# A change to a kernel

A Trainium2 kernel in raw Bass. Each change is traced through the code before it is run; then its result is given, and at the end why.

## The inputs

From the reference program:

~~~python
kernel_name = 'mk_adaln_d2_jaxref_r8_429ca6'
~~~

The reference program's inputs, by name, type and shape:

~~~text
L0_attn_x: float32 [32, 256, 128]
L0_attn_w_q: float32 [128, 128]
L0_attn_w_k: float32 [128, 128]
L0_attn_w_v: float32 [128, 128]
L0_attn_g_q: float32 [8]
L0_attn_g_k: float32 [8]
L0_attn_w_o: float32 [128, 128]
L0_attn_b_o: float32 [128]
L0_attn_gamma: float32 [128]
L0_attn_beta: float32 [128]
L0_ffn_controller: float32 [128, 32, 4]
L0_ffn_f1: float32 [128, 32, 4, 32]
L0_ffn_bias: float32 [32, 4, 32]
L0_ffn_f2: float32 [32, 4, 32, 128]
L0_c: float32 [32, 128]
L0_wmod: float32 [128, 768]
L1_attn_Wq: float32 [128, 128]
L1_attn_bq: float32 [128]
L1_attn_Wk: float32 [128, 128]
L1_attn_bk: float32 [128]
L1_attn_Wv: float32 [128, 128]
L1_attn_bv: float32 [128]
L1_attn_Wo: float32 [128, 128]
L1_attn_bo: float32 [128]
L1_ffn_w1_w: float32 [512, 128]
L1_ffn_w1_s: float32 [512]
L1_ffn_w2_w: float32 [512, 128]
L1_ffn_w2_s: float32 [512]
L1_ffn_h1_w: float32 [512, 512]
L1_ffn_h1_s: float32 [512]
L1_ffn_h2_w: float32 [512, 512]
L1_ffn_h2_s: float32 [512]
L1_ffn_w3_w: float32 [128, 512]
L1_ffn_w3_s: float32 [128]
L1_c: float32 [32, 128]
L1_wmod: float32 [128, 768]
~~~

## The kernel

This version passes the check below. Parts that the changes do not touch are left out, as marked.

~~~python
from contextlib import ExitStack
import numpy as np
import concourse.bass as bass
from concourse import mybir
F32 = mybir.dt.float32
F32R = mybir.dt.float32r
F16 = mybir.dt.float16
BF16 = mybir.dt.bfloat16
I32 = mybir.dt.int32
ALU = mybir.AluOpType
ACT = mybir.ActivationFunctionType
AX = mybir.AxisListType
P = 128
B = 32
T = 256
D = 128
TT = T // P
H = 16
HD = D // H
G = 4
MOD = 6 * D
LN_EPS = 1e-5
CHUNKS = 8
UNIT = 257
UNIT_PAD = 260
ROW_CA0, ROW_SA0, ROW_GA0, ROW_GABO0, ROW_CB0, ROW_SB0, ROW_GB0, ROW_GA1, ROW_GABO1 = range(9)
ROWS = 9
SA, CA, GA, SB, CB, GB = range(6)
NORM_FLOOR = 1e-24
SPLIT_SCALE = 64.0
COLLAPSE, SHARPNESS = 0.27, 15.0
RSQRT_MAGIC = float(0x5F3759DF)
RSQRT_STEPS = 9
RSQRT_LEAD = 0.375
def bf16_parts(row):
    parts = np.zeros((P, row.size), np.float32)
    for i in range(3):
        left = row - parts.sum(axis=0, dtype=np.float32)
        parts[i] = (left.view(np.uint32) & np.uint32(0xFFFF0000)).view(np.float32)
    return parts
def wait(eng, sem, n):
# ... lines 42 to 47 stand in the diff
    with eng.Fori(0, pair_count) as i:
        step(i * 2 + pair_first, pair_first % 2)
        step(i * 2 + (pair_first + 1), (pair_first + 1) % 2)
    for b in range(pair_first + 2 * pair_count, last + 1):
        step(b, b % 2)
def setup_phase(nc, ctx, dram, sbuf, psum):
    def sem(name):
        return dram["semaphores"].enter_context(nc.semaphore(name))
    cond_loaded, wmod_loaded = sem("cond_loaded"), sem("wmod_loaded")
    weights_loaded, tanh_ready, silu_step = sem("weights_loaded"), sem("tanh_ready"), sem("silu_step")
    mod_psum, rows_step, rows_ready, table_stored = sem("mod_psum"), sem("rows_step"), sem("rows_ready"), sem("table_stored")
    cond = ctx.enter_context(nc.sbuf_tensor("cond", [P, 2, B], F32))
    cond_tanh = ctx.enter_context(nc.sbuf_tensor("cond_tanh", [P, 2, B], F32))
    cond_twice = ctx.enter_context(nc.sbuf_tensor("cond_twice", [P, 2, B], F32))
    cond_silu = ctx.enter_context(nc.sbuf_tensor("cond_silu", [P, 2, B], F32))
    wmod = ctx.enter_context(nc.sbuf_tensor("wmod", [P, 2, MOD], F32))
    bo_rows = ctx.enter_context(nc.sbuf_tensor("bo_rows", [B, 2, D], F32))
    rows = ctx.enter_context(nc.sbuf_tensor("rows", [B, ROWS, D], F32))
    sign = ctx.enter_context(nc.sbuf_tensor("sign", [B, 3, D], F32))
    size = ctx.enter_context(nc.sbuf_tensor("size", [B, 3, D], F32))
    minus = ctx.enter_context(nc.sbuf_tensor("minus", [B, 3, D], F32))
    col_minus = ctx.enter_context(nc.sbuf_tensor("col_minus", [P, B], F32))
    col_sign = ctx.enter_context(nc.sbuf_tensor("col_sign", [P, B], F32))
    col_size = ctx.enter_context(nc.sbuf_tensor("col_size", [P, B], F32))
    modcol = sbuf["modcol"]
    mod_ps = psum[0:B, 0:4 * 512].rearrange("b (l n) -> b l n", l=2)
    col_ps = psum[:, 4 * 512:4 * 512 + 5 * B].rearrange("p (j b) -> p j b", j=5)
    cols = [CA, SA, CB, SB, GB]
    with nc.Block() as block:
        @block.sync
        def _(sp):
            for layer in range(2):
                sp.dma_start(cond[:, layer, :], dram["condT"][layer]).then_inc(cond_loaded, 16)
            for layer in range(2):
                sp.dma_start(wmod[:, layer, :], dram["wmod"][layer]).then_inc(wmod_loaded, 16)
                sp.dma_start(bo_rows[:, layer, :], dram["bo"][layer].partition_broadcast(B)).then_inc(wmod_loaded, 16)
            for dst, src in dram["loads"]:
                sp.dma_start(dst, src).then_inc(weights_loaded, 16)
            sp.wait_ge(rows_ready, 1)
            sp.dma_start(dram["table"], rows[:, :, :]).then_inc(table_stored, 16)
            sp.wait_ge(table_stored, 16)
            sp.wait_ge(weights_loaded, 16 * len(dram["loads"]))
        @block.scalar
        def _(act):
            act.wait_ge(cond_loaded, 32)
            nc.scalar.activation(cond_tanh[:, :, :], cond[:, :, :], ACT.Tanh, scale=0.5).then_inc(tanh_ready, 1)
        @block.tensor
        def _(pe):
            pe.wait_ge(silu_step, 2)
            pe.wait_ge(wmod_loaded, 64)
            for layer in range(2):
                for n0, n in ((0, 512), (512, MOD - 512)):
                    nc.tensor.matmul(mod_ps[:, layer, n0:n0 + n], cond_silu[:, layer, :],
                                     wmod[:, layer, n0:n0 + n], start=True, stop=True)
            for j, part in enumerate(cols):
                last = nc.tensor.matmul(col_ps[:, j, :], wmod[:, 1, part * D:(part + 1) * D],
                                        cond_silu[:, 1, :], start=True, stop=True)
            last.then_inc(mod_psum, 1)
        @block.gpsimd
        def _(pool):
            for what, value in dram["fills"]:
                last = nc.gpsimd.memset(what, value)
        @block.vector
        def _(dve):
            dve.wait_ge(tanh_ready, 1)
            nc.vector.scalar_tensor_tensor(out=cond_twice[:, :, :], in0=cond_tanh[:, :, :], scalar=1.0,
                                           in1=cond[:, :, :], op0=ALU.add, op1=ALU.mult).then_inc(silu_step, 1)
            dve.wait_ge(silu_step, 1)
            nc.vector.tensor_scalar(cond_silu[:, :, :], cond_twice[:, :, :], 0.5, None, ALU.mult).then_inc(silu_step, 1)
            dve.wait_ge(mod_psum, 1)
            dve.wait_ge(wmod_loaded, 64)
            def part(layer, which):
                return mod_ps[:, layer, which * D:(which + 1) * D]
            gates = ((0, GA), (0, GB), (1, GA))
            for row, layer, which, plus in ((ROW_CA0, 0, CA, 1.0), (ROW_SA0, 0, SA, 0.0),
                                            (ROW_CB0, 0, CB, 1.0), (ROW_SB0, 0, SB, 0.0)):
                nc.vector.tensor_scalar(rows[:, row, :], part(layer, which), plus, None, ALU.add)
            for j, plus in ((0, 1.0), (1, 0.0), (2, 1.0), (3, 0.0)):
                nc.vector.tensor_scalar(modcol[:, j, :], col_ps[:, j, :], plus, None, ALU.add)
            for n, (layer, which) in enumerate(gates):
# ... lines 128 to 147 left out
def attention_0(nc, ctx, dram, sbuf, psum):
# ... lines 149 to 153 left out
    def sb(name, shape, dt=F32):
        return ctx.enter_context(nc.sbuf_tensor("a0_" + name, shape, dt))
    X, ident, ident16 = sbuf["X"], sbuf["ident"], sbuf["ident16"]
# ... lines 157 to 180 left out
    SC = [psum[:, 1024 * i:1024 * (i + 1)] for i in range(2)]
    PO = psum[:, 2048:2048 + UNIT]
    PT, PQ = psum[:, 2560:3072], psum[:, 3072:3584]
# ... lines 184 to 218 left out
    with nc.Block() as block:
        @block.sync
        def _(sp):
# ... lines 222 to 241 left out
            for dst, src in dram["experts_loads"]:
                sp.dma_start(dst, src).then_inc(dram["experts_loaded"], 16)
            stepped(sp, 0, B - 1, 4, 12, step)
        @block.tensor
        def _(pe):
# ... lines 247 to 271 left out
            def turn_keys(n, p):
# ... lines 273 to 275 left out
                for t in range(TT):
                    for g in range(G):
                        last = nc.tensor.transpose(PT16[:, g * T + t * P:g * T + (t + 1) * P],
                                                   stack[p][:, 1, t * H + G * g:t * H + G * (g + 1), :, :].rearrange("p h s d -> p (h s d)"),
                                                   ident16[:, :])
                last.then_inc(kstack_psum, 1)
            def turn_queries(n, p):
                pe.wait_ge(kT_done, n + 1)
                for t in range(TT):
                    for g in range(G):
                        last = nc.tensor.transpose(PT16[:, g * T + t * P:g * T + (t + 1) * P],
                                                   stack[p][:, 0, t * H + G * g:t * H + G * (g + 1), :, :].rearrange("p h s d -> p (h s d)"),
                                                   ident16[:, :])
# ... lines 289 to 356 left out
        def _(act):
# ... lines 358 to 361 left out
            def gate(n, p):
# ... lines 363 to 372 left out
                nc.scalar.activation(gate_q[p][:, :, :].rearrange("p t (v d) -> p (t v) d", d=HD),
                                     gate_tanh[:, 0, :, :].rearrange("p t v -> p (t v)").unsqueeze(2).broadcast_to([P, TT * H, HD]),
# ... lines 375 to 397 left out
        def _(pool):
# ... lines 399 to 405 left out
            def modulate(n, p):
# ... lines 407 to 409 left out
                nc.gpsimd.tensor_tensor(scaled[:, :, :], xhat[:, :, :],
                                        mod_norm[p][:, 0:1, :].broadcast_to([P, TT, D]), ALU.mult).then_inc(scaled_done, 1)
                pool.wait_ge(scaled_done, n + 1)
                wait(pool, turned, n)
                nc.gpsimd.tensor_tensor(h[:, :, :], scaled[:, :, :],
                                        mod_norm[p][:, 1:2, :].broadcast_to([P, TT, D]), ALU.add).then_inc(h_done, 1)
# ... lines 416 to 419 left out
            def gate_out(n, p):
# ... lines 421 to 424 left out
                nc.gpsimd.tensor_tensor(tiles(n), tiles(n), mod_gate[p][:, 1:2, :].broadcast_to([P, TT, D]),
# ... lines 426 to 436 left out
        def _(dve):
# ... lines 438 to 448 left out
            def standardise(n, src, dst, mom, rstd, rstd_done, done):
                dve.wait_ge(rstd_done, n + 1)
                for t in range(TT):
                    last = nc.vector.tensor_scalar(dst[:, t, :], src(t), mom[:, t, 0:1], rstd[:, t:t + 1], ALU.subtract, ALU.mult)
# ... lines 453 to 511 left out
            def scale(n):
                dve.wait_ge(newton, n * RSQRT_STEPS + RSQRT_STEPS)
                wait(dve, stacks_done, n)
                nc.vector.tensor_tensor(qkn[:, :, :, :].rearrange("p k t (h d) -> p t k h d", d=HD),
                                        PQ.rearrange("p (t k h d) -> p t k h d", t=TT, k=2, d=HD),
                                        rnorm[:, :].rearrange("p (t k h) -> p t k h", t=TT, k=2).unsqueeze(4).broadcast_to([P, TT, 2, H, HD]),
# ... lines 518 to 546 left out
            def values(n, p):
# ... lines 548 to 550 left out
                nc.vector.tensor_tensor(vdiag[p], PV.rearrange("p (a r d) -> p a r d", r=G, d=HD),
                                        gate_k[:, :].rearrange("p (a r) -> p a r", r=G).unsqueeze(3).broadcast_to([P, TT * G, G, HD]),
# ... lines 553 to 628 left out
    with nc.Block() as block:
        @block.gpsimd
        def _(pool):
# ... lines 632 to 635 left out
CB_ = 8
NCHUNK = B // CB_
CG = CB_ * T // GT
# ... lines 639 to 642 left out
def score_bound(nc, ctx, dram, sbuf, psum):
    def sem(name):
        return dram["semaphores"].enter_context(nc.semaphore("s1_" + name))
    def sb(name, shape, dt=F32):
        return ctx.enter_context(nc.sbuf_tensor("s1_" + name, shape, dt))
# ... lines 648 to 686 left out
def experts_0(nc, ctx, dram, sbuf, psum):
    def sem(name):
        return dram["semaphores"].enter_context(nc.semaphore("e_" + name))
    def sb(name, shape, dt=F32):
        return ctx.enter_context(nc.sbuf_tensor("e_" + name, shape, dt))
    X, ident, minus_half, eps = (sbuf[k] for k in ("X", "ident", "minus_half", "eps"))
    ctrl, f1, f2, bias, tie, first_row = sbuf["experts"]
    mod_norm = [sb(f"mod_norm{i}", [P, 2, D]) for i in range(HB)]
    gates = sb("gates", [P, CB_, D])
# ... lines 696 to 701 left out
    takenT = sb("takenT", [P, 2 * CB_, T])
    slots = [sb(f"slots{i}", [P, SLOTS * CG]) for i in range(2)]
    inner = [sb(f"inner{i}", [P, EB, CG]) for i in range(2)]
    relued = [sb(f"relued{i}", [P, EB, CG]) for i in range(ROUNDS)]
    givenT = [sb(f"givenT{i}", [P, TG, D]) for i in range(4)]
    delta = [sb(f"delta{i}", [P, TT, D]) for i in range(2)]
    unread = sb("unread", [P, 1])
    tie_parts, part_rows = sb("tie_parts", [P, GT], BF16), sb("part_rows", [P, P], BF16)
    sent = [s[:, :].rearrange("p (s g) -> p s g", g=CG) for s in slots]
    given = [s[:, :].rearrange("p (g s) -> p g s", s=SLOTS) for s in slots]
    bank = [psum[:, 512 * i:512 * (i + 1)] for i in range(8)]
    B_HT, B_TAKEN = bank[0][:, 0:T], bank[0][:, T:2 * T]
    B_SCORE, B_OUT = bank[1][:, 0:T], bank[1][:, T:2 * T]
    B_TURN, B_SLOTS = bank[2:4], bank[4:8]
    w_loaded, mod_loaded, gates_loaded, ties_ready = dram["experts_loaded"], sem("mod_loaded"), sem("gates_loaded"), sem("ties")
    half_psum = sem("half_psum")
    stats_done, moments_done, vareps_done, rstd_done, centred_done, h_done = map(
        sem, ("stats", "moments", "vareps", "rstd", "centred", "h"))
    turned, turned_done, logits_psum, best_done, takenT_done = map(
        sem, ("turned", "turned_done", "logits_psum", "best", "takenT"))
    sent_psum, sent_done, inner_psum, inner_done, relued_done = map(
        sem, ("sent_psum", "sent", "inner_psum", "inner", "relued"))
    given_psum = [sem(f"given_psum{half}") for half in range(2)]
    given_dve, given_act = map(sem, ("given_dve", "given_act"))
    turned_back, givenT_dve, givenT_act, out_psum, delta_done, x_done = map(
        sem, ("turned_back", "givenT_dve", "givenT_act", "out_psum", "delta", "x_done"))
    bound_squares, bound_sums, bound_vector, bound_done = score_bound(nc, ctx, dram, sbuf, psum)
    TB_ = CB_ * TT
    LAG = CB_ + 1
    STEPS = B + LAG + 1
    QUARTERS = range(4, 8)
    def front(n):
        return 0 <= n < B
    def back(i):
        u = i - LAG
        return divmod(u, CB_) if 0 <= u < B else (None, None)
    def handed_before_score(i):
        u = min(max(i - LAG, 0), B)
        return CB_ * (u // CB_) + 2 * max(0, u % CB_ - 4)
    HALVED = [i for i in range(STEPS) if front(i - 1) and back(i)[1] in (2, 3)]
    def second_banks(m, r, half):
        if m == NCHUNK - 1 and r % 2:
            return [bank[4], bank[5]] if half else [bank[0], bank[1]]
        return [bank[6], bank[7]] if half else [bank[2], bank[3]]
    def tiles(n):
        return X[:, n * TT:(n + 1) * TT, :]
    def rows_of(n, row, count):
        return dram["table"][n:n + 1, row:row + count, :].rearrange("o r d -> (o r d)").partition_broadcast(P)
    with nc.Block() as block:
        @block.sync
        def _(sp):
            def load(n):
                wait(sp, mod_loaded, 16 * n)
                wait(sp, h_done, n - HB + 1)
                sp.dma_start(mod_norm[n % HB][:, :, :], rows_of(n, ROW_CB0, 2)).then_inc(mod_loaded, 16)
            def load_gates(m):
                wait(sp, delta_done, m * CB_)
                for j in range(CB_):
                    sp.dma_start(gates[:, j, :], rows_of(m * CB_ + j, ROW_GB0, 1)).then_inc(gates_loaded, 16)
            for n in range(HB):
                load(n)
            load_gates(0)
            for n in range(HB, B):
                if n % CB_ == 0 and n >= 3 * CB_:
                    load_gates(n // CB_ - 2)
                load(n)
            for m in range(NCHUNK - 2, NCHUNK):
                load_gates(m)
        @block.tensor
        def _(pe):
            def turn(i):
                wait(pe, turned_done, i)
                if front(i):
                    wait(pe, h_done, i + 1)
                    for t in range(TT):
                        last = nc.tensor.transpose(B_HT[:, t * P:(t + 1) * P], h[i % HB][:, t, :], ident[:, :])
                if front(i - 1):
                    wait(pe, takenT_done, i)
                    for t in range(TT):
                        last = nc.tensor.transpose(B_TAKEN[:, t * P:(t + 1) * P], takenT[:, (i - 1) % (2 * CB_), t * P:(t + 1) * P],
                                                   ident[:, :])
                last.then_inc(turned, 1)
            def score(i):
# ... lines 785 to 790 stand in the diff
            def send(i):
                wait(pe, turned_done, i + 1)
                wait(pe, sent_done, i - 1)
                wait(pe, given_act, max(0, (i - LAG - 4) // CB_ + 1) * ROUNDS)
                n = i - 1
                for t in range(TT):
                    for g in range(TG):
                        rows = slice(GT * g, GT * (g + 1))
                        last = nc.tensor.matmul(B_SLOTS[g][:, t * SLOTS:(t + 1) * SLOTS], h[n % HB][rows, t, :],
                                                hT_taken[i % 2][rows, T + t * SLOTS:T + (t + 1) * SLOTS], start=True, stop=True)
                last.then_inc(sent_psum, 1)
            def send_half(i, half):
                wait(pe, turned_done, i + 1)
                wait(pe, sent_done, i - 1)
                if half == 1:
                    wait(pe, half_psum, HALVED.index(i) + 1)
                n = i - 1
                for t in range(TT):
                    for b in range(2):
                        rows = slice(GT * (2 * half + b), GT * (2 * half + b + 1))
                        cols = slice(half * T + t * SLOTS, half * T + (t + 1) * SLOTS)
                        last = nc.tensor.matmul(B_SLOTS[b][:, cols], h[n % HB][rows, t, :],
                                                hT_taken[i % 2][rows, T + t * SLOTS:T + (t + 1) * SLOTS], start=True, stop=True)
                last.then_inc(half_psum if half == 0 else sent_psum, 1)
            def first_matrices(m, r):
                wait(pe, sent_done, (m + 1) * CB_)
                if r < 2:
                    wait(pe, givenT_dve, m * (TB_ // 2))
                    wait(pe, givenT_act, m * (TB_ // 2))
                else:
                    wait(pe, inner_done, m * ROUNDS + (r - 1))
                for e in range(EB):
                    for s in range(NS_):
                        slot = s * NE + r * EB + e
                        last = nc.tensor.matmul(B_TURN[r % 2][NF * s:NF * (s + 1), e * CG:(e + 1) * CG], f1[:, slot, :],
                                                sent[m % 2][:, slot, :], start=True, stop=True)
                last.then_inc(inner_psum, 1)
            def second_matrices(i, m, r):
                wait(pe, relued_done, m * ROUNDS + (r + 1))
                if m == NCHUNK - 1:
                    wait(pe, bound_done, 1)
                alone = m == NCHUNK - 1
                for half in range(2):
                    if alone and r == 1 and half == 0:
                        wait(pe, turned_done, B + 1)
                        wait(pe, takenT_done, B)
                        wait(pe, delta_done, m * CB_)
                    if alone and r == 1 and half == 1:
                        wait(pe, sent_done, B)
                    if r == 0 and half == 0:
                        wait(pe, inner_done, (m + 1) * ROUNDS)
                    if r == 0 and half == 1:
                        wait(pe, sent_done, min(i - 1, B))
                    wait(pe, (given_dve, given_act)[half], m * ROUNDS + (r - 1 if alone else r))
                    for e in range(EB):
                        for b in range(2):
                            rows = slice(NF * (2 * half + b), NF * (2 * half + b + 1))
                            last = nc.tensor.matmul(second_banks(m, r, half)[b][:, e * CG:(e + 1) * CG], f2[rows, r * EB + e, :],
                                                    relued[r][rows, e, :], start=True, stop=True)
                    last.then_inc(given_psum[half], 1)
            def turn_back(m, q):
                if q < 2:
                    wait(pe, given_dve, (m + 1) * ROUNDS)
                    wait(pe, given_act, (m + 1) * ROUNDS)
                else:
                    wait(pe, (givenT_dve, givenT_act)[q % 2], m * (TB_ // 2) + q // 2)
                for g in range(TG):
                    last = nc.tensor.transpose(B_TURN[q % 2][:, g * P:(g + 1) * P], given[m % 2][:, q * TG + g, :], ident[:, :])
                last.then_inc(turned_back, 1)
            def hand_back(m, j, choices):
                wait(pe, takenT_done, choices)
                wait(pe, delta_done, m * CB_ + j)
                for t in range(TT):
                    q = j * TT + t
                    wait(pe, (givenT_dve, givenT_act)[q % 2], m * (TB_ // 2) + (q // 2 + 1))
                    for g in range(TG):
                        tokens = slice(t * P + GT * g, t * P + GT * (g + 1))
                        last = nc.tensor.matmul(B_OUT[GT * g:GT * (g + 1), t * D:(t + 1) * D],
                                                takenT[:, (m * CB_ + j) % (2 * CB_), tokens], givenT[q % 4][:, g, :],
                                                start=True, stop=True)
                last.then_inc(out_psum, 1)
            wait(pe, w_loaded, 16 * len(dram["experts_loads"]))
            wait(pe, ties_ready, 1)
            for i in range(STEPS):
                m, s = back(i)
# ... lines 876 to 881 stand in the diff
                    first_matrices(m, 2 * s)
                    first_matrices(m, 2 * s + 1)
                if i == B + 1:
                    wait(pe, turned_done, B + 1)
                    bound_sums(pe)
                if s in (2, 3):
                    second_matrices(i, m, 2 * (s - 2))
                if s in QUARTERS:
                    turn_back(m, 4 * (s - 4))
                    turn_back(m, 4 * (s - 4) + 1)
                if i in HALVED:
                    send_half(i, 0)
                if front(i):
                    score(i)
                if i in HALVED:
# ... lines 897 to 902 stand in the diff
                    turn_back(m, 4 * (s - 4) + 2)
                    turn_back(m, 4 * (s - 4) + 3)
                    hand_back(m, 2 * (s - 4), min(i + 1, B))
        def results_out(eng, copy, done, m, r, s0):
            half = s0 // 2
            wait(eng, given_psum[half], m * ROUNDS + (r + 1))
            for b in range(2):
                slot = (s0 + b) * NE + r * EB
                last = copy(given[m % 2][:, :, slot:slot + EB], second_banks(m, r, half)[b].rearrange("p (e g) -> p g e", g=CG))
            last.then_inc(done, 1)
        def turned_out(eng, copy, done, m, q):
            wait(eng, turned_back, m * TB_ + (q + 1))
            wait(eng, out_psum, m * CB_ + (q // TT - 1))
            copy(givenT[q % 4][:, :, :].rearrange("p g d -> p (g d)"), B_TURN[q % 2]).then_inc(done, 1)
        @block.scalar
        def _(act):
            def front_out(i):
                wait(act, turned, i + 1)
                wait(act, logits_psum, i - 1)
                wait(act, sent_psum, i - 2)
                part = slice(0 if front(i) else T, 2 * T if front(i - 1) else T)
                nc.scalar.copy(hT_taken[i % 2][:, part], bank[0][:, part]).then_inc(turned_done, 1)
            def sent_out(n):
                wait(act, sent_psum, n + 1)
                wait(act, turned_back, (n // CB_ - 1) * TB_)
                if n + 1 in HALVED:
                    by_group = psum[:, 4 * 512:6 * 512].rearrange("p (b a t s) -> p t s a b", b=2, a=2, t=TT)
                else:
                    by_group = psum[:, 4 * 512:8 * 512].rearrange("p (a b x t s) -> p x t s a b", a=2, b=2, x=2, t=TT)[:, 0]
                for t in range(TT):
                    g0 = (n % CB_ * TT + t) * TG
                    last = nc.scalar.copy(sent[n // CB_ % 2][:, :, g0:g0 + TG].rearrange("p s (a b) -> p s a b", b=2), by_group[:, t])
                last.then_inc(sent_done, 1)
            def relu(m, r):
                wait(act, inner_done, m * ROUNDS + (r + 1))
                for half in range(2):
                    wait(act, given_psum[half], (m - 1) * ROUNDS + (r + 1))
                nc.scalar.activation(relued[r][:, :, :], inner[r % 2][:, :, :], ACT.Relu).then_inc(relued_done, 1)
            for i in range(STEPS):
                m, s = back(i)
                if i <= B:
                    front_out(i)
                if s in (0, 1):
                    relu(m, 2 * s)
                    relu(m, 2 * s + 1)
                if s in (2, 3):
                    results_out(act, nc.scalar.copy, given_act, m, 2 * (s - 2), 2)
                if s in QUARTERS:
                    turned_out(act, nc.scalar.copy, givenT_act, m, 4 * (s - 4) + 1)
                if front(i - 1):
                    sent_out(i - 1)
                if s in (2, 3):
                    results_out(act, nc.scalar.copy, given_act, m, 2 * (s - 2) + 1, 2)
                if s in QUARTERS:
                    turned_out(act, nc.scalar.copy, givenT_act, m, 4 * (s - 4) + 3)
        @block.gpsimd
        def _(pool):
            def root(n):
                wait(pool, moments_done, n + 1)
                nc.gpsimd.tensor_tensor(vareps[:, :], moments[:, :, 1], eps[:, 0:TT], ALU.add).then_inc(vareps_done, 1)
                wait(pool, vareps_done, n + 1)
                wait(pool, h_done, n)
                nc.gpsimd.tensor_tensor(rstd[:, :], vareps[:, :], minus_half[:, 0:TT], ALU.pow).then_inc(rstd_done, 1)
            def residual(n):
                wait(pool, delta_done, n + 1)
                nc.gpsimd.tensor_tensor(tiles(n), tiles(n), delta[n % 2][:, :, :], ALU.add).then_inc(x_done, 1)
            for n in range(3):
                root(n)
            for i in range(STEPS):
                m, s = back(i)
                before, at = back(i - 1)
                if at in QUARTERS:
                    residual(before * CB_ + 2 * (at - 4) + 1)
                if s in QUARTERS:
                    residual(m * CB_ + 2 * (s - 4))
                if front(i + 3):
                    root(i + 3)
        @block.vector
        def _(dve):
            def centre(n):
                wait(dve, moments_done, n)
                for t in range(TT):
# ... lines 985 to 1008 left out
            def choose(n):
# ... lines 1010 to 1015 left out
                wait(dve, out_psum, n - 2 * CB_ + 1)
                nc.vector.tensor_tensor(by_group(takenT[:, n % (2 * CB_), :]), by_group(B_SCORE),
                                        best[:, :].unsqueeze(2).broadcast_to([P, T // GT, GT]), ALU.is_equal).then_inc(takenT_done, 1)
            def add_bias(m, r):
                wait(dve, inner_psum, m * ROUNDS + (r + 1))
                wait(dve, relued_done, m * ROUNDS + (r - 1))
                nc.vector.tensor_tensor(inner[r % 2][:, :, :], B_TURN[r % 2].rearrange("p (e g) -> p e g", g=CG),
                                        bias[:, r * EB:(r + 1) * EB].unsqueeze(2).broadcast_to([P, EB, CG]), ALU.add).then_inc(inner_done, 1)
            def gate(m, j):
                wait(dve, gates_loaded, 16 * CB_ * (m + 1))
                n = m * CB_ + j
                wait(dve, out_psum, n + 1)
                wait(dve, x_done, n - 1)
                nc.vector.tensor_tensor(delta[n % 2][:, :, :], B_OUT.rearrange("p (t d) -> p t d", t=TT),
                                        gates[:, j:j + 1, :].broadcast_to([P, TT, D]), ALU.mult).then_inc(delta_done, 1)
# ... lines 1031 to 1037 left out
            for i in range(STEPS):
                m, s = back(i)
                before, at = back(i - 1)
                if at in QUARTERS:
# ... lines 1042 to 1051 left out
                if s in QUARTERS:
                    turned_out(dve, nc.vector.tensor_copy, givenT_dve, m, 4 * (s - 4))
                if front(i + 2):
                    modulate(i + 2)
                if front(i):
                    choose(i)
                if s in QUARTERS:
                    turned_out(dve, nc.vector.tensor_copy, givenT_dve, m, 4 * (s - 4) + 2)
                    gate(m, 2 * (s - 4))
                if front(i + 3):
# ... lines 1062 to 1067 left out
def attention_1(nc, ctx, dram, sbuf, psum, with_max):
# ... lines 1069 to 1073 left out
    def sb(name, shape, dt=F32):
        if name not in sbuf["a1"]:
            sbuf["a1"][name] = ctx.enter_context(nc.sbuf_tensor("a1_" + name, shape, dt))
        return sbuf["a1"][name]
    X, ident, minus_half, eps, modcol = (sbuf[k] for k in ("X", "ident", "minus_half", "eps", "modcol"))
# ... lines 1079 to 1091 left out
    SC = [psum[:, 1024 * i:1024 * (i + 1)] for i in range(2)]
    PO = psum[:, 2048:2560]
    PT, PQ = psum[:, 2560:3072], psum[:, 3072:3584]
# ... lines 1095 to 1103 left out
    heads_turned, oT_done, projected, delta_done, x_biased, x_done = map(
# ... lines 1105 to 1127 left out
    def table(i, lo, hi):
        return rope[:, i, :, lo:hi].unsqueeze(2).broadcast_to([P, TT, 2 * H, hi - lo])
    round_piece, compare_piece, sum_piece = weight_check(nc, dram, sbuf)
    def sync(sp):
# ... lines 1132 to 1138 left out
        for dst, src in dram["ffn_loads"]:
            sp.dma_start(dst, src).then_inc(dram["ffn_loaded"], 16)
# ... lines 1141 to 1143 left out
    def tensor(pe):
# ... lines 1145 to 1161 left out
        def turn_stack(n, k):
# ... lines 1163 to 1167 left out
            src, dst = (kstack, kstack, qstack, qstack)[k], (PT, PQ)[k % 2]
            for i in range(2):
                g = 2 * (k % 2) + i
                for t in range(TT):
                    last = nc.tensor.transpose(dst[:, i * T + t * P:i * T + (t + 1) * P].bitcast(F32R),
# ... lines 1173 to 1194 left out
        def scores(b, p, c):
# ... lines 1196 to 1203 left out
            for kb in range(TT):
                for r in range(2):
                    rows = slice(32 * (r0 + r), 32 * (r0 + r) + 32)
                    dst = SC[c % 2][:, (TT * r + kb) * T:(TT * r + kb + 1) * T]
                    last = nc.tensor.matmul(dst, kT[p][rows, g, kb * P:(kb + 1) * P], qT[p][rows, g, :],
                                            start=True, stop=not with_max)
                    if with_max:
                        last = nc.tensor.matmul(dst, sel[:, G * g + r0 + r, :], maxT[:, :], start=False, stop=True)
# ... lines 1212 to 1224 left out
        def turn_sums(n):
            pe.wait_ge(sums_done, n + 1)
            wait(pe, delta_done, n)
# ... lines 1228 to 1282 left out
    def scalar(act):
        def stacks_out(n, p, k):
            act.wait_ge(stacks_psum, n * 4 + (STACK_ORDER.index(k) + 1))
            wait(act, scores_ready, n * CHUNKS - CHUNKS)
            dst = (kT if k == 1 else qT)[p]
            nc.scalar.copy(dst[:, 2:4, :].rearrange("p g k -> p (g k)"), PQ).then_inc(odd_out, 1)
# ... lines 1289 to 1315 left out
    def gpsimd(pool):
# ... lines 1317 to 1329 left out
        def bias_x(n, p):
            pool.wait_ge(mod_gate_loaded[p], n * 8 + (16 - 8 * p))
            pool.wait_ge(xhat_done, n + 1)
            nc.gpsimd.tensor_tensor(tiles(n), tiles(n), mod_gate[p][:, 1:2, :].broadcast_to([P, TT, D]),
# ... lines 1334 to 1348 left out
    def vector(dve):
# ... lines 1350 to 1371 left out
        def add_biases(n):
# ... lines 1373 to 1375 left out
            nc.vector.tensor_tensor(qk[:, :, :, :].rearrange("p t h d -> p t (h d)"), PQ.rearrange("p (t c) -> p t c", t=TT),
                                    bqk[:, :].unsqueeze(1).broadcast_to([P, TT, 2 * D]), ALU.add).then_inc(qk_done, 1)
# ... lines 1378 to 1389 left out
        def split(n):
# ... lines 1391 to 1398 left out
            def twice(i):
                return turned_qk[:, i, :, :].unsqueeze(2).broadcast_to([P, TT * H, 2, HD])
# ... lines 1401 to 1405 left out
        def stacks_out(n, p, k):
            dve.wait_ge(stacks_psum, n * 4 + (STACK_ORDER.index(k) + 1))
            wait(dve, scores_ready, n * CHUNKS - CHUNKS)
            dst = (kT if k == 0 else qT)[p]
            nc.vector.tensor_copy(dst[:, 0:2, :].rearrange("p g k -> p (g k)"), PT).then_inc(even_out, 1)
# ... lines 1411 to 1414 left out
        def divide(n):
# ... lines 1416 to 1421 left out
            nc.vector.tensor_tensor(heads_out_tok[:, :, :], by_head[:, :, 0:HD],
                                    recip[:, :].unsqueeze(2).broadcast_to([P, TT * H, HD]), ALU.mult).then_inc(heads_tok_done, 1)
        def residual(n, p):
# ... lines 1425 to 1427 left out
            nc.vector.tensor_tensor(delta[:, :, :], PP[:, T:2 * T].rearrange("p (t d) -> p t d", t=TT),
                                    mod_gate[p][:, 0:1, :].broadcast_to([P, TT, D]), ALU.mult).then_inc(delta_done, 1)
            dve.wait_ge(delta_done, n + 1)
# ... lines 1431 to 1503 left out
def attention_1_bounded(nc, ctx, dram, sbuf, psum):
# ... lines 1505 to 1509 left out
    def sb(name, shape, dt=F32):
        if name not in sbuf["a1"]:
            sbuf["a1"][name] = ctx.enter_context(nc.sbuf_tensor("a1_" + name, shape, dt))
        return sbuf["a1"][name]
    X, ident, ident16, minus_half, eps, modcol = (sbuf[k] for k in ("X", "ident", "ident16", "minus_half", "eps", "modcol"))
# ... lines 1515 to 1529 left out
    SC = [psum[:, 1024 * i:1024 * (i + 1)] for i in range(2)]
    PO = psum[:, 2048:2560]
    PT, PQ = psum[:, 2560:3072], psum[:, 3072:3584]
# ... lines 1533 to 1559 left out
    def table(i, lo, hi):
        return rope[:, i, :, lo:hi].unsqueeze(2).broadcast_to([P, TT, 2 * H, hi - lo])
# ... lines 1562 to 1564 left out
    def sync(sp):
# ... lines 1566 to 1573 left out
        for dst, src in dram["ffn_loads"]:
            sp.dma_start(dst, src).then_inc(dram["ffn_loaded"], 16)
        stepped(sp, 0, B - 1, 4, 12, step)
    def tensor(pe):
# ... lines 1578 to 1595 left out
        def turn_keys(n, p):
            pe.wait_ge(stacks_done, n + 1)
            pe.wait_ge(qk_done, n + 2 if not (isinstance(n, int) and n + 2 > B) else B)
            for t in range(TT):
                for g in range(G):
                    src = kstack[p][:, t * H + G * g:t * H + G * (g + 1), :, :].rearrange("p h s d -> p (h s d)")
                    last = nc.tensor.transpose(PQ16[:, g * T + t * P:g * T + (t + 1) * P], src, ident16[:, :])
            last.then_inc(kstack_psum, 1)
        def turn_queries(n, p):
            pe.wait_ge(values_done, n + 1)
            for t in range(TT):
                for g in range(G):
                    src = qstack[p][:, t * H + G * g:t * H + G * (g + 1), :, :].rearrange("p h s d -> p (h s d)")
                    last = nc.tensor.transpose(PT16[:, g * T + t * P:g * T + (t + 1) * P], src, ident16[:, :])
# ... lines 1610 to 1704 left out
    def gpsimd(pool):
# ... lines 1706 to 1718 left out
        def gate(n, p):
# ... lines 1720 to 1723 left out
            nc.gpsimd.tensor_tensor(tiles(n), tiles(n), mod_gate[p][:, 1:2, :].broadcast_to([P, TT, D]),
# ... lines 1725 to 1735 left out
    def vector(dve):
# ... lines 1737 to 1758 left out
        def add_biases(n):
# ... lines 1760 to 1762 left out
            nc.vector.tensor_tensor(qk[:, :, :, :].rearrange("p t h d -> p t (h d)"), PQ.rearrange("p (t c) -> p t c", t=TT),
                                    bqk[:, :].unsqueeze(1).broadcast_to([P, TT, 2 * D]), ALU.add).then_inc(qk_done, 1)
# ... lines 1765 to 1783 left out
        def twice(i):
            return turned_qk[:, i, :, :].unsqueeze(2).broadcast_to([P, TT * H, 2, HD])
# ... lines 1786 to 1807 left out
        def divide(n):
# ... lines 1809 to 1814 left out
            nc.vector.tensor_tensor(heads_out_tok[:, :, :], by_head[:, :, 0:HD],
                                    recip[:, :].unsqueeze(2).broadcast_to([P, TT * H, HD]), ALU.mult).then_inc(heads_tok_done, 1)
# ... lines 1817 to 1850 left out
def attention_1_setup(nc, ctx, dram, sbuf, psum):
    vpad = sbuf["vpad1"]
    zeroed = dram["semaphores"].enter_context(nc.semaphore("s1_zeroed"))
    with nc.Block() as block:
        @block.gpsimd
        def _(pool):
# ... lines 1857 to 1865 left out
        def _(dve):
            nc.vector.tensor_copy(sbuf["ident_r"][:, :], sbuf["ident"][:, :])
FT = 512
FTT = FT // P
# ... lines 1870 to 1876 left out
def ffn_1(nc, ctx, dram, sbuf, psum, split):
# ... lines 1878 to 1882 left out
    def sb(name, shape, dt=F32):
        if name not in sbuf["ffn"]:
            sbuf["ffn"][name] = ctx.enter_context(nc.sbuf_tensor("ffn_" + name, shape, dt))
        return sbuf["ffn"][name]
    X, ident, minus_half, eps, modcol = (sbuf[k] for k in ("X", "ident", "minus_half", "eps", "modcol"))
# ... lines 1888 to 1896 left out
    bank = [psum[:, 512 * i:512 * (i + 1)] for i in range(8)]
# ... lines 1898 to 1925 left out
    def pair(m):
        return bank[2 + 2 * (m % 2)], bank[3 + 2 * (m % 2)]
# ... lines 1928 to 1934 left out
    def sync(sp):
        def store(n):
            sp.wait_ge(x_done, n + 1)
            dst = dram["out"]
            dst = dst[:, bass.ds(n * FTT, FTT), :] if not isinstance(n, int) else dst[:, n * FTT:(n + 1) * FTT, :]
            sp.dma_start(dst, tiles(n)).then_inc(dram["out_stored"], 16)
        stepped_tiles(sp, store)
        sp.wait_ge(dram["out_stored"], 16 * NT)
    def tensor(pe):
# ... lines 1944 to 1949 left out
        def product(dst, layer, w0, k, first, last):
            parts = (hi, lo) if split else (full,)
            for i, part in enumerate(parts):
                ins = nc.tensor.matmul(dst, weights[:, w0:w0 + P], part[layer][:, k, :],
                                       start=first and i == 0, stop=last and i == len(parts) - 1)
            return ins
        def turn(n):
# ... lines 1957 to 1959 left out
            for t in range(FTT):
                last = nc.tensor.transpose(bank[6][:, t * P:(t + 1) * P], xhat[:, t, :], ident[:, :])
# ... lines 1962 to 1969 left out
        def last_layer(n):
            wait(pe, y_done, n)
            for k in range(KH):
                value_ready(3, n, k)
                last = product(bank[7], 3, W3 + k * D, k, k == 0, k == KH - 1)
            last.then_inc(psum_done[3], 1)
        def hidden(layer, n, w0, m):
# ... lines 1977 to 1983 left out
            for k in range(KH):
                if m == 0:
                    value_ready(layer, n, k)
                last = product(bank[m % 2], layer, w0 + k * HID + m * P, k, k == 0, k == KH - 1)
            last.then_inc(psum_done[layer], 1)
        def turn_back(n):
            pe.wait_ge(y_done, n + 1)
            pe.wait_ge(full_done[0], n + 4 if not is_last(n, 3) else NT)
            for t in range(FTT):
                last = nc.tensor.transpose(bank[6][:, t * P:(t + 1) * P], y[:, t * P:(t + 1) * P], ident[:, :])
# ... lines 1994 to 2016 left out
    def scalar(act):
# ... lines 2018 to 2025 left out
        def gelu(layer, n, m):
            act.wait_ge(psum_done[layer], n * KH + (m + 1))
            wait(act, psum_done[layer + 1], n * sums[layer + 1])
            nc.scalar.activation(full[layer + 1][:, m, :], bank[m % 2], ACT.Gelu,
                                 scale=scales[:, 1 + layer, m:m + 1]).then_inc(full_done[layer + 1], 1)
            if split:
                nc.scalar.activation(hi[layer + 1][:, m, :], bank[m % 2], ACT.Gelu,
# ... lines 2033 to 2088 left out
    def vector(dve):
# ... lines 2090 to 2109 left out
        def modulate(n):
            dve.wait_ge(turned, n + 1)
            wait(dve, psum_done[0], n * KH)
            for i in range(FB):
                last = nc.vector.tensor_scalar(full[0][:, 0, i * T:(i + 1) * T], bank[6][:, i * T:(i + 1) * T],
# ... lines 2115 to 2128 left out
        def y_out(n):
            dve.wait_ge(psum_done[3], n + 1)
            wait(dve, turned_back, n)
            for i in range(FB):
                last = nc.vector.tensor_scalar(y[:, i * T:(i + 1) * T], bank[7][:, i * T:(i + 1) * T],
                                               col(out_scale, n, i), None, ALU.mult)
            last.then_inc(y_done, 1)
        def residual(n):
            dve.wait_ge(turned_back, n + 1)
            nc.vector.tensor_tensor(tiles(n), tiles(n), bank[6].rearrange("p (t d) -> p t d", t=FTT), ALU.add).then_inc(x_done, 1)
# ... lines 2139 to 2190 left out
def ffn_1_setup(nc, ctx, dram, sbuf, psum):
    def sem(name):
        return dram["semaphores"].enter_context(nc.semaphore("s2_" + name))
    def sb(name, shape, dt=F32):
        return ctx.enter_context(nc.sbuf_tensor("s2_" + name, shape, dt))
# ... lines 2196 to 2198 left out
    with nc.Block() as block:
        @block.tensor
        def _(pe):
# ... lines 2202 to 2204 left out
        def _(dve):
# ... lines 2206 to 2216 left out
def adaln_program(nc, ins, out):
    with ExitStack() as ctx:
        def sb(name, shape, dt=F32):
            return ctx.enter_context(nc.sbuf_tensor(name, shape, dt))
        psum_all = ctx.enter_context(nc.psum_tensor("psum_all", [P, 8 * 512], F32))
        psum = psum_all[:, :]
        X = sb("X", [P, B * TT, D])
        sbuf = {
            "X": X, "ident": sb("ident", [P, P]), "ident16": sb("ident16", [P, P], F16),
# ... lines 2226 to 2256 left out
        with ExitStack() as layer:
            def sbe(name, shape, dt=F32):
                return layer.enter_context(nc.sbuf_tensor(name, shape, dt))
# ... lines 2260 to 2265 left out
            with ExitStack() as part:
                def sb0(name, shape, dt=F32):
                    return part.enter_context(nc.sbuf_tensor(name, shape, dt))
# ... lines 2269 to 2272 left out
                dram["loads"] += [
# ... lines 2274 to 2276 left out
                    (sbuf["ident16"][:, :], ins["ident16"]),
# ... lines 2278 to 2286 left out
        with ExitStack() as layer:
            def sb2(name, shape, dt=F32):
                return layer.enter_context(nc.sbuf_tensor(name, shape, dt))
# ... lines 2290 to 2298 left out
            with ExitStack() as part:
                def sb1(name, shape, dt=F32):
                    return part.enter_context(nc.sbuf_tensor(name, shape, dt))
# ... lines 2302 to 2311 left out
                with nc.Block() as block:
                    @block.sync
                    def _(sp):
                        either(sp, small, "sync", bounded, general)
                    @block.tensor
                    def _(pe):
                        either(pe, small, "tensor", bounded, general)
                    @block.scalar
                    def _(act):
                        either(act, small, "scalar", bounded, general)
                    @block.gpsimd
                    def _(pool):
                        either(pool, small, "gpsimd", bounded, general)
                    @block.vector
                    def _(dve):
# ... lines 2327 to 2329 left out
            with ExitStack() as part:
# ... lines 2331 to 2333 left out
                with nc.Block() as block:
                    @block.sync
                    def _(sp):
                        either(sp, fits, "sync", exact, general)
                    @block.tensor
                    def _(pe):
                        either(pe, fits, "tensor", exact, general)
                    @block.scalar
                    def _(act):
                        either(act, fits, "scalar", exact, general)
                    @block.gpsimd
                    def _(pool):
                        either(pool, fits, "gpsimd", exact, general)
                    @block.vector
                    def _(dve):
                        either(dve, fits, "vector", exact, general)
DEBUG = {}
def kernel(**inputs):
# ... lines 2352 to 2365 left out
    def by_head(w, heads):
        return w.reshape(*w.shape[:-1], H, HD)[..., heads, :].reshape(w.shape)
    def inputs_first(w):
        return c(w.T.reshape(-1, P, w.shape[0]).transpose(1, 0, 2).reshape(P, -1))
# ... lines 2370 to 2372 left out
    arrays = {
# ... lines 2374 to 2395 left out
        "ident": np.eye(P, dtype=f32), "ident16": np.eye(P, dtype=np.float16),
    }
    nc = bacc.Bacc("TRN2", target_bir_lowering=False, num_devices=1)
    ins = {k: nc.dram_tensor(f"in_{k}", v.shape, mybir.dt.from_np(v.dtype), kind="ExternalInput").ap() for k, v in arrays.items()}
    out = nc.dram_tensor("out", a["L0_attn_x"].shape, F32, kind="ExternalOutput").ap()
    adaln_program(nc, ins, out)
    return run_bass_kernel_spmd(nc, [{f"in_{k}": v for k, v in arrays.items()}], core_ids=[0]).results[0]["out"]
~~~

## The check

Each version is built for the chip and then run in the instruction-level simulator with its race detector on. The run must end, and the outputs must be finite and agree with the reference within bounds. A version can fail by a data race, a semaphore race, a deadlock, NaN or inf, wrong values, a read of memory that it has not written, or a refusal by the build. The simulator fills memory that was never written with NaN and refuses most reads of bytes that still belong to an earlier tile. The race detector takes semaphore waits and drains, with what follows from them, as order. Queue order serves between TensorE's matmuls and transposes, except in the row-tile case below; on another engine it does not order a compute instruction's write after an earlier compute instruction's read, whatever the distance. It also counts as data races, when nothing orders them, two engines on one PSUM bank and 32-partition quadrant, reads included; two matmuls from different row tiles of one tiling mode into one bank and quadrant; and two Pool instructions in which different Q7 cores both read or both write the same 16 partitions, the cores being counted from each operand's start partition. A wait on an engine's compute instruction covers its earlier compute instructions. Most reads of SBUF or PSUM bytes last written under another tensor's name are refused, padding included.

## Change 1, to the kernel above

~~~diff
--- before.py
+++ after.py
@@ -42,6 +42,9 @@
     if isinstance(n, int) and n <= 0:
         return
     eng.wait_ge(sem, n)
+def keep_busy(nc, dst, ident16, n):
+    for _ in range(n):
+        nc.tensor.matmul(dst, ident16[:, :], ident16[:, :].unsqueeze(1).broadcast_to([P, dst.shape[1] // P, P]), start=True, stop=True)
 def stepped(eng, first, last, pair_first, pair_count, step):
     for b in range(first, pair_first):
         step(b, b % 2)
@@ -785,6 +788,8 @@
                 wait(pe, turned_done, i + 1)
                 wait(pe, takenT_done, i)
                 wait(pe, delta_done, handed_before_score(i))
+                if i in HALVED:
+                    keep_busy(nc, B_OUT, sbuf["ident16"], 2)
                 nc.tensor.matmul(B_SCORE, ctrl[:, :], hT_taken[i % 2][:, 0:T], start=True, stop=False)
                 nc.tensor.matmul(B_SCORE, part_rows[:, :], tie_parts[:, :].unsqueeze(1).broadcast_to([P, T // GT, GT]),
                                  start=False, stop=True).then_inc(logits_psum, 1)
@@ -876,6 +881,8 @@
                 before, at = back(i - 1)
                 if i <= B:
                     turn(i)
+                if i < LAG:
+                    keep_busy(nc, bank[2], sbuf["ident16"], 1)
                 if at in QUARTERS:
                     hand_back(before, 2 * (at - 4) + 1, min(i, B))
                 if s in (0, 1):
@@ -897,6 +904,8 @@
                     send_half(i, 1)
                 elif front(i - 1):
                     send(i)
+                if i < LAG:
+                    keep_busy(nc, bank[2], sbuf["ident16"], 1 if i else 12)
                 if s in (2, 3):
                     second_matrices(i, m, 2 * (s - 2) + 1)
                 if s in QUARTERS:
~~~

### Trace

1. Hunks in order.
 - `keep_busy` (module level): n TensorE matmuls, stationary and moving operand both `ident16`, `start=True, stop=True`, no increment.
 - `score`: two such matmuls on `B_OUT` (bank 1, columns 256–511) when `i in HALVED`, after the three waits.
 - Loop, after `turn(i)`: one on `bank[2]` while `i < LAG`.
 - Loop, after the sends: 12 at i=0, else one, on `bank[2]` while `i < LAG`.

2. Are the operands legal? `ident16` is fp16 [128,128]. On `bank[2]`, `dst.shape[1] // P` is 4, so the moving operand is [128,4,128], 512 columns into one 2 KiB bank. On `B_OUT` it is 2, 256 columns. The output is fp32 in PSUM, 128 partitions. A 2-D output against a stride-0 3-D moving operand is the form of the `tie_parts` matmul. The Trainium skill's PSUM page limits one output to one bank; both fit exactly inside one.

3. Who writes `ident16`? It is allocated through `sb` on the program's outer `ctx`, so it outlives the layer stacks. The pair `(sbuf["ident16"][:, :], ins["ident16"])` is in `dram["loads"]`, and setup's sync queue ends on `weights_loaded` at the full count. The same name holds throughout, so the read is of written bytes.

4. Loop constants: `CB_`=8, B=32, so LAG=9 and STEPS=42. `bank[2]` gets matmuls at i=0..8. `HALVED` needs u%8 in (2,3) with u=i-9 and i-1<32: 11, 12, 19, 20, 27, 28; i=35 drops out since i-1=34.

5. Does anything else touch bank 2 during i=0..8? `back(i)` gives u negative, so s is None: no `first_matrices`, `second_matrices`, `turn_back`, `results_out`, `turned_out`. `B_SLOTS` is `bank[4:8]`, and `front_out` reads only `bank[0]`. `sent_out` reads columns from 4*512 upward. The front of the DVE reads `B_SCORE` in bank 1. `bound_sums` waits for i=33. Some DVE lines and `score_bound` are left out; no printed line puts a bank 2 access there.

6. Can attention_0's readers of bank 2 (`SC[1]`, columns 1024–2047) still run at i=0? They belong to an earlier `nc.Block`. The first filler also follows `turn(0)`, which waits for `h_done` 1 of this phase. The setup fills, which show no increment in the printed lines and serve later blocks, rest on the same block boundary.

7. Handover at i=9: `first_matrices(0,0)` overwrites bank 2 with `start=True`. Both are TensorE, contraction over 128 rows, so no differing row tiles meet; the PSUM page says matmul writes land in issue order. DVE reads only after `inner_psum`, incremented by the later matmul, which covers the fillers. The row-tiled `second_matrices` first reaches bank 2 at i=11, behind `relued_done`.

8. Could the `B_OUT` filler destroy a result not yet read? First trip, i=11: u=2, the wait value is 0, and no `hand_back` has run (first at i=13). At i=19, u=10: 8*1+2*max(0,2-4)=8. `hand_back(0,7)` was issued at i=17, so 8 results are out and `delta_done`>=8 says all eight `gate` reads finished. At i=20 it is 8 again. At i=27 and 28, u=18 and 19, it is 16, with 16 results handed. The next `hand_back` comes at i=21 or 29 and rewrites all of `B_OUT`.

9. Bank 1 also holds `B_SCORE`: could DVE be reading it? `wait(pe, takenT_done, i)` is passed before the filler, and `choose(i-1)` ends with that increment. Its preceding DVE reads on the queue are covered by the same wait. `choose(i)` waits on the logits produced after the filler. ACT reads bank 1 only through `second_banks` with m=3, r odd, at i=35 and 36. No collision.

10. Accumulation bits: the filler's `start=True` clears bank 1's bits, but it precedes the score pair, whose first matmul itself starts a group. No filler stands between the two halves of that pair; the final `logits_psum` remains on the second.

11. Semaphores and progress: no wait or increment is added, and each `last.then_inc` still names its own matmul. The 29 fillers on bank 2 and twelve on `B_OUT` cannot block.

12. The riskiest new access is the `B_OUT` write at i=19 against `gate` on DVE; `wait(pe, delta_done, handed_before_score(i))`, equal to 8 there, closes it, with `takenT_done` closing the other half of the bank. Nothing read depends on filler data. The forecast is that this version passes.

Verdict before the run: it passes the check (chance of passing: 93 in 100).

### Result

The version passed the check. It also gave the right result on a Trainium2 chip.

## Why change 1 passed

A near version failed with a data race:

~~~text
PsumBankConflict: PSUM bank conflict (core 0): DVE READ(psum_all) and the earlier PE WRITE(psum_all) both use PSUM bank 1, partitions 0-31, and nothing orders them: the earlier instruction is PE instruction #3047 and engine DVE is only synchronized with PE instructions through #3023.
Prior Instruction I-3578 :  PE Matmult out=[dt.float32@psum_all_set+768:[[4096, 128], [1, 256]]] in=[dt.float16@ident16_set:[[128, 128], [0, 2], [1, 128]], dt.float16@ident16_set:[[128, 128], [1, 128]]] start_tensor_calc=True stop_tensor_calc=True tile_size=(128, 128) tile_position=(0, 0) 
[cut]
~~~

From that version to this one:

~~~diff
--- before.py
+++ after.py
@@ -789,4 +789,6 @@
                 wait(pe, takenT_done, i)
                 wait(pe, delta_done, handed_before_score(i))
+                if i in HALVED:
+                    keep_busy(nc, B_OUT, sbuf["ident16"], 2)
                 nc.tensor.matmul(B_SCORE, ctrl[:, :], hT_taken[i % 2][:, 0:T], start=True, stop=False)
                 nc.tensor.matmul(B_SCORE, part_rows[:, :], tie_parts[:, :].unsqueeze(1).broadcast_to([P, T // GT, GT]),
@@ -880,7 +882,6 @@
                 if i <= B:
                     turn(i)
-                if front(i) and s not in (0, 1, *QUARTERS):
-                    wait(pe, delta_done, (m or 0) * CB_)
-                    keep_busy(nc, B_OUT, sbuf["ident16"], 2)
+                if i < LAG:
+                    keep_busy(nc, bank[2], sbuf["ident16"], 1)
                 if at in QUARTERS:
                     hand_back(before, 2 * (at - 4) + 1, min(i, B))
@@ -904,10 +905,8 @@
                 elif front(i - 1):
                     send(i)
-                if front(i) and s not in (0, 1, *QUARTERS):
-                    keep_busy(nc, B_OUT, sbuf["ident16"], 2 if i else 24)
+                if i < LAG:
+                    keep_busy(nc, bank[2], sbuf["ident16"], 1 if i else 12)
                 if s in (2, 3):
                     second_matrices(i, m, 2 * (s - 2) + 1)
-                    if front(i):
-                        keep_busy(nc, B_OUT, sbuf["ident16"], 2)
                 if s in QUARTERS:
                     turn_back(m, 4 * (s - 4) + 2)
~~~

The riskiest place is bank 1, which `B_SCORE` and `B_OUT` share. VectorE reads `B_SCORE` in `choose` and `B_OUT` in `gate`, while the filler writes `B_OUT` from TensorE.

In `score`, the filler stands after `wait(pe, takenT_done, i)` and `wait(pe, delta_done, handed_before_score(i))`. The first orders it after `choose(i-1)`. The second gives 0, 0, 8, 8, 16, 16 at i = 11, 12, 19, 20, 27, 28, equal to the results handed out by then, so every earlier `gate` read is finished. `choose(i)` waits for the logits that follow the filler. The other fillers go to `bank[2]` while `i < LAG`, when `back(i)` gives no stage that uses it.

The near version put `B_OUT` fillers after `turn`, after the sends and after `second_matrices`; the last two places are behind the score matmul whose `logits_psum` releases VectorE. Its message names a 256-column fp16 `ident16` matmul at offset 768, which is `B_OUT`, and a VectorE read of bank 1 synchronised with PE only through an earlier instruction. The read is likely `choose` on `B_SCORE`: other columns, same bank. The rule, from the message and the PSUM page, goes by bank and 32-partition quadrant, not by address.

The trace in hindsight. The forecast was right. Steps 8 and 9 decided it: they close VectorE's earlier `choose` and `gate` reads of bank 1 with the two waits ahead of the filler. Step 11 counts "The 29 fillers on bank 2 and twelve on `B_OUT`". The true bank 2 count is 9 after `turn` plus 12 plus 8, which is 29, and 6 times 2 is 12, so both hold. Step 8's "the wait value is 0" at i=11 also holds at i=12. One sentence of step 9 is false: ACT does not read bank 1 at i=35 and 36, because its `results_out` calls pass 2 as `s0`, so `half` is 1 and `second_banks` gives `bank[4]` and `bank[5]` for m=3 and r odd. No printed ACT line of `experts_0` reads bank 1, so the step's conclusion stands. Steps 5 and 6 rested on left-out lines of VectorE and `score_bound`, and on the block boundary; the simulator run shows no conflict there.

To carry over. When filler matmuls go into a PSUM bank, check every reader of the whole bank, other columns included, and place them after the waits that finish the earlier reads and before the increment that releases the next one.
